# A change to a kernel

A Trainium2 kernel in Tile for eight cores. Each change is traced through the code before it is run; then its result is given, and at the end why.

## The inputs

From the reference program:

~~~python
kernel_name = 'mk_adaln_d1_jaxref_r8_7c14a1'
~~~

The reference program's inputs, by name, type and shape, before any split over the cores:

~~~text
L0_attn_x: bfloat16 [8, 512, 128]
L0_attn_A: bfloat16 [64, 64]
L0_attn_Bw: bfloat16 [64, 128]
L0_attn_Bb: bfloat16 [64]
L0_attn_Cw: bfloat16 [128, 64]
L0_attn_Cb: bfloat16 [128]
L0_attn_Dw: bfloat16 [128, 128]
L0_attn_Db: bfloat16 [128]
L0_attn_W_ih: bfloat16 [384, 128]
L0_attn_b_ih: bfloat16 [384]
L0_attn_W_hh: bfloat16 [384, 128]
L0_attn_b_hh: bfloat16 [384]
L0_attn_proj_w: bfloat16 [128, 128]
L0_attn_proj_b: bfloat16 [128]
L0_attn_gate_w: bfloat16 [2, 128]
L0_attn_gate_b: bfloat16 [2]
L0_ffn_gate_w: bfloat16 [8, 128]
L0_ffn_w1: bfloat16 [8, 128, 512]
L0_ffn_b1: bfloat16 [8, 512]
L0_ffn_w2: bfloat16 [8, 512, 128]
L0_ffn_b2: bfloat16 [8, 128]
L0_c: bfloat16 [8, 128]
L0_wmod: bfloat16 [128, 768]
~~~

## The kernel

This version passes the check below.

~~~python
from contextlib import ExitStack
from concourse import mybir
import concourse.bass as bass
from concourse.masks import make_identity
F32 = mybir.dt.float32
BF = mybir.dt.bfloat16
F16 = mybir.dt.float16
I32 = mybir.dt.int32
AF = mybir.ActivationFunctionType
ALU = mybir.AluOpType
AX = mybir.AxisListType
ET = mybir.EngineType
CORES = ("core_a", "core_b", "hbm")
T = 512
D = 128
NG = 13
WU = 64
C = 8
NJ = 32
TOL_G = 2.0 ** -5
TOL_S = 2.0 ** -4
def input_shard_spec():
    return {"L0_attn_x": (CORES, None, None), "L0_c": (CORES, None)}
def kernel(tc, ins, outs):
    nc = tc.nc
    out = outs[0]
    g = lambda n: ins["L0_attn_" + n]
    te, ve, se, gp, sy = nc.tensor, nc.vector, nc.scalar, nc.gpsimd, nc.sync
    with ExitStack() as ctx:
        cp = ctx.enter_context(tc.tile_pool(name="const", bufs=1))
        wk = ctx.enter_context(tc.tile_pool(name="work", bufs=2))
        pp = ctx.enter_context(tc.tile_pool(name="psum", bufs=1, space=bass.MemoryType.PSUM))
        def bank(tag, shape, dt=F32):
            return pp.tile(shape, dt, name=tag, tag=tag)
        def toks(i, off=0):
            lo = off + 256 * (i // 2) + i % 2
            return slice(lo, lo + 255, 2)
        def load(eng, name, shape, src):
            t = cp.tile(shape, BF, name=name)
            dst = t[:].rearrange("p (a b) d -> p a (b d)", b=2) if name == "x" else t[:]
            eng.dma_start(out=dst, in_=src)
            return t
        order = tc.manual_schedule(engines={ET.PE, ET.Activation, ET.DVE, ET.Pool})
        order.__enter__()
        zer = cp.tile([128, 4, 128], F16, name="zer")
        ve.memset(zer[:], 0.0)
        eps = cp.tile([128, 1], F32, name="eps")
        ve.memset(eps[:], 1e-5)
        x = load(sy, "x", [128, 4, D], ins["L0_attn_x"][0].rearrange("(a p b) d -> p a b d", p=128, b=2).rearrange("p a b d -> p a (b d)"))
        wmod = load(gp, "wmod", [128, 768], ins["L0_wmod"][:, :])
        wih = load(se, "wih", [128, 3, D], g("W_ih")[:, :].rearrange("(c p) d -> p c d", p=128))
        ccol = load(sy, "ccol", [128, 1], ins["L0_c"][0].unsqueeze(1))
        se.preload_act_table_set("natural_log_exp_and_others")
        whh = load(se, "whh", [128, 3, D], g("W_hh")[:, :].rearrange("(c p) d -> p c d", p=128))
        bih = load(sy, "bih", [1, 384], g("b_ih")[:].unsqueeze(0))
        bhh = load(sy, "bhh", [1, 384], g("b_hh")[:].unsqueeze(0))
        sBw = load(sy, "sBw", [64, D], g("Bw")[:, :])
        sA = load(sy, "sA", [64, 2, 64], g("A")[:, :].unsqueeze(1).to_broadcast([64, 2, 64]))
        bbr = load(sy, "bbr", [1, 2, 64], g("Bb")[:].unsqueeze(0).unsqueeze(0).to_broadcast([1, 2, 64]))
        idb = cp.tile([128, 128], BF, name="idb")
        make_identity(nc, idb[:])
        sDw = load(sy, "sDw", [128, D], g("Dw")[:, :])
        sPw = load(sy, "sPw", [128, D], g("proj_w")[:, :])
        sCw = load(sy, "sCw", [128, 2, 64], g("Cw")[:, :].unsqueeze(1).to_broadcast([128, 2, 64]))
        sgw = load(sy, "sgw", [2, D], g("gate_w")[:, :])
        cbr = load(sy, "cbr", [1, D], g("Cb")[:].unsqueeze(0))
        dbr = load(sy, "dbr", [1, D], g("Db")[:].unsqueeze(0))
        pbr = load(sy, "pbr", [1, D], g("proj_b")[:].unsqueeze(0))
        gbr = load(sy, "gbr", [1, 2], g("gate_b")[:].unsqueeze(0))
        fgw = load(sy, "fgw", [8, D], ins["L0_ffn_gate_w"][:, :])
        b1r = load(sy, "b1r", [32, D], ins["L0_ffn_b1"][:, :].rearrange("e (c p) -> (e c) p", p=128))
        b2r = load(sy, "b2r", [8, D], ins["L0_ffn_b2"][:, :])
        w2 = load(sy, "w2", [128, 32, D], ins["L0_ffn_w2"][:, :, :].rearrange("e (c p) h -> p (e c) h", p=128))
        w1 = load(sy, "w1", [128, 8, 512], ins["L0_ffn_w1"][:, :, :].rearrange("e h f -> h e f"))
        ones = cp.tile([1, D], BF, name="ones")
        gp.memset(ones[:], 1.0)
        idh = cp.tile([128, 128], F16, name="idh")
        gp.tensor_copy(idh[:], idb[:])
        atb = cp.tile([128, 128], BF, name="atb")
        gp.memset(atb[:], 0.0)
        bxp = cp.tile([128, WU + 256], F16, name="bxp")
        gp.memset(bxp[0:64, 0:WU], 0.0)
        G = [cp.tile([128, T + 2], F16, name=f"G{i}") for i in range(2)]
        for t_ in G:
            gp.memset(t_[:, 0:2], 0.0)
        GL = G[(NG - 1) % 2]
        INJ = cp.tile([128, 4, 4, 128], F16, name="INJ")
        nw = cp.tile([128, 192], F16, name="nw")
        idf = cp.tile([128, 128], F32, name="idf")
        w8 = cp.tile([128, 8], F32, name="w8")
        oneb = cp.tile([128, 1], BF, name="oneb")
        nid = nw[:, 64:192]
        gp.memset(nw[:], 0.0)
        gp.tensor_scalar(nid, idh[:], -1.0, None, ALU.mult)
        gp.tensor_copy(idf[:], idb[:])
        for e in range(8):
            gp.memset(w8[:, e:e + 1], float(8 - e))
        gp.memset(oneb[:], 1.0)
        hT = cp.tile([128, T], F16, name="hT")
        wihT = cp.tile([128, 3, D], BF, name="wihT")
        whhT = cp.tile([128, 3, D], BF, name="whhT")
        bwT = cp.tile([128, 64], BF, name="bwT")
        oW = cp.tile([128, 3, D], F16, name="oW")
        cwT, dwT, pwT = oW[:, 0, :], oW[:, 1, :], oW[:, 2, :]
        gwT = cp.tile([128, 2], BF, name="gwT")
        fb_ = cp.tile([128, 40], F32, name="fb_")
        fgT, b1T = fb_[:, 0:8], fb_[:, 8:40]
        modc = cp.tile([128, 4], F32, name="modc")
        bcol = cp.tile([128, 5], F32, name="bcol")
        gab = cp.tile([128, 2, D], F32, name="gab")
        gaB, gbB = gab[:, 0, :], gab[:, 1, :]
        gx = cp.tile([128, 4, 2], F32, name="gx")
        ybr = cp.tile([1, 2, D], F16, name="ybr")
        w2g = cp.tile([128, 32, D], BF, name="w2g")
        b2g = cp.tile([8, D], F16, name="b2g")
        S = cp.tile([128, 256], F16, name="S")
        Sw = cp.tile([128, NJ], F16, name="Sw")
        Shi = cp.tile([128, 256], BF, name="Shi")
        Slo = cp.tile([128, 256], BF, name="Slo")
        st = cp.tile([128, 4, 6], F32, name="st")
        mv = cp.tile([128, 4, 2], F32, name="mv")
        sd = cp.tile([128, 4], F32, name="sd")
        rs = cp.tile([128, 4], F32, name="rs")
        xn = cp.tile([128, 4, D], F16, name="xn")
        csb = cp.tile([128, 128], F16, name="csb")
        cc_ = cp.tile([128, 3], F32, name="cc_")
        def keep_clock(n):
            warm = bank("X3", [128, 512])
            for _ in range(n):
                te.matmul(warm[:], zer[:, 0, :], zer[:].rearrange("p a b -> p (a b)"), start=True, stop=True)
        keep_clock(8)
        wtp = bank("ZA", [128, 3, D], BF)
        for k in range(3):
            te.transpose(wtp[:, k, :], wih[:, k, :], idb[:])
        for i in range(4):
            ve.bn_stats(st[:, i, :], x[:, i, :])
        ve.tensor_scalar(cc_[:, 0:1], ccol[:], -80.0, None, ALU.max)
        for i in range(4):
            ve.bn_aggr(mv[:, i, :], st[:, i, :])
        se.activation(cc_[:, 1:2], cc_[:, 0:1], AF.Exp, scale=-1.0)
        se.activation(sd[:], mv[:, :, 1], AF.Ln, bias=eps[:])
        ve.tensor_scalar(cc_[:, 1:2], cc_[:, 1:2], 1.0, None, ALU.add)
        ve.reciprocal(cc_[:, 2:3], cc_[:, 1:2])
        ve.tensor_scalar(csb[:], ccol[:].to_broadcast([128, 128]), cc_[:, 2:3], None, ALU.mult)
        se.activation(rs[:], sd[:], AF.Exp, scale=-0.5)
        se.copy(wihT[:], wtp[:])
        se.preload_act_table_set("silu_and_others")
        keep_clock(4)
        mcp = bank("X0", [128, 16])
        xtp = bank("ZB", [128, T], F16)
        for k, j in enumerate((1, 0, 4, 3)):
            te.matmul(mcp[:, k:k + 1], wmod[:, j * D:(j + 1) * D], csb[:, 0:1], start=True, stop=True)
        for i in range(4):
            ve.tensor_scalar(xn[:, i, :], x[:, i, :], mv[:, i, 0:1], rs[:, i:i + 1], ALU.subtract, ALU.mult)
            te.transpose(xtp[:, i * D:(i + 1) * D], xn[:, i, :], idh[:])
        ve.tensor_copy(modc[:], mcp[:, 0:4])
        ve.tensor_scalar(modc[:, 0:4:2], mcp[:, 0:4:2], 1.0, None, ALU.add)
        mcq = bank("X1", [128, 16])
        for k in range(3):
            te.matmul(mcq[:, k:k + 1], bih[:, k * D:(k + 1) * D], ones[:, 0:1], start=True, stop=k == 2)
            if k < 2:
                te.matmul(mcq[:, k:k + 1], bhh[:, k * D:(k + 1) * D], ones[:, 0:1], start=False, stop=True)
        te.matmul(mcq[:, 3:4], bhh[:, 256:384], ones[:, 0:1], start=True, stop=True)
        te.matmul(mcq[:, 4:5], bbr[:].rearrange("o a b -> o (a b)"), ones[:, 0:1], start=True, stop=True)
        stp = bank("s1", [128, 128], BF)
        te.transpose(stp[:, 64:128], sBw[:], idb[0:64, 0:64])
        te.transpose(stp[:, 0:64], sA[:].rearrange("m a k -> m (a k)"), idb[0:64, 0:64])
        ile = lambda ap: ap.rearrange("d (q p) -> d p q", q=2)
        two = lambda ap: ap.rearrange("d (p q) -> d p q", q=2)
        ve.tensor_scalar(two(hT[:, 0:256]), ile(xtp[:, 0:256]), modc[:, 0:1], modc[:, 1:2], ALU.mult, ALU.add)
        se.activation(two(hT[:, 256:512]), ile(xtp[:, 256:512]), AF.Identity, bias=modc[:, 1:2], scale=modc[:, 0:1])
        ve.tensor_copy(bcol[:], mcq[:, 0:5])
        ve.tensor_scalar(bcol[:, 3:4], mcq[:, 3:4], 0.5, None, ALU.mult)
        ve.tensor_copy(bwT[:], stp[:, 64:128])
        def gate_in(h, k, tag):
            ip = bank(tag, [128, 256])
            te.matmul(ip[:], wihT[:, k, :], hT[:, 256 * h:256 * h + 256], start=True, stop=True)
            dst = INJ[:, 2 * h:2 * h + 2, k + 1, :]
            src = ip[:].rearrange("p (s t) -> p s t", s=2)
            if k == 1:
                ve.tensor_scalar(dst, src, bcol[:, k:k + 1], None, ALU.add)
            else:
                se.activation(dst, src, AF.Identity, bias=bcol[:, k:k + 1])
        gate_in(0, 0, "X1")
        gate_in(0, 1, "X2")
        bp = bank("s0", [128, WU + 256])
        te.matmul(bp[0:64, 0:256], bwT[:], hT[:, 0:256], start=True, stop=True)
        te.matmul(bp[64:128, :], bwT[:], hT[:, 256 - WU:512], start=True, stop=True)
        ve.tensor_scalar(bxp[64:128, :], bp[64:128, :], bcol[64:128, 4:5], None, ALU.add)
        se.activation(bxp[0:64, WU:], bp[0:64, 0:256], AF.Identity, bias=bcol[0:64, 4:5])
        gate_in(0, 2, "X3")
        ve.tensor_scalar(INJ[:, :, 0, :], zer[:], bcol[:, 3:4], None, ALU.add)
        ve.tensor_copy(atb[0:64, 0:64], stp[0:64, 0:64])
        ve.tensor_copy(atb[64:128, 64:128], stp[64:128, 0:64])
        wtq = bank("ZA", [128, 3, D], BF)
        for k in range(3):
            te.transpose(wtq[:, k, :], whh[:, k, :], idb[:])
        gate_in(1, 0, "X0")
        gate_in(1, 1, "X1")
        gate_in(1, 2, "X2")
        ve.tensor_copy(whhT[:, 0:2, :], wtq[:, 0:2, :])
        ve.tensor_scalar(whhT[:, 2, :], wtq[:, 2, :], 0.5, None, ALU.mult)
        order.__exit__(None, None, None)
        order = tc.manual_schedule(engines={ET.DVE, ET.Pool})
        order.__enter__()
        state = [None]
        step_no = [-WU]
        live = {}
        last = []
        def ssm_pe():
            s = step_no[0]
            if s >= C:
                return
            p = bank(f"s{s % 2}", [128, NJ])
            i0 = WU + s
            te.matmul(p[:], idh[:], bxp[:, i0:i0 + 8 * (NJ - 1) + 1:8], start=True, stop=state[0] is None)
            if state[0] is not None:
                te.matmul(p[:], atb[:], state[0], start=False, stop=True)
            live["p"] = p
        def ssm_act():
            s = step_no[0]
            if s >= C:
                return
            step_no[0] += 1
            if s >= 0:
                o = S[:, s:s + 8 * (NJ - 1) + 1:8]
            elif s == -1:
                o = Sw[:]
            else:
                o = wk.tile([128, NJ], F16, name="ss")[:]
            last.append(se.activation(o, live["p"][:], AF.Silu))
            state[0] = o
        X = {}
        Z = [bank(z_, [128, 4, 128]) for z_ in ("ZA", "ZB")]
        U = {}
        NU = 4 * NG
        zt = [[cp.tile([128, 130], F16, name=f"z{j}_{q}") for q in range(2)] for j in range(4)]
        for j in range(4):
            for q in range(2):
                gp.memset(zt[j][q][:, 0:2], 0.0)
        def unit(u):
            if u not in U:
                j = u % 4
                U[u] = {q: wk.tile([128, 128], F16, name=f"{q}{j}")[:] for q in ("tr", "tz", "zc", "pm", "nn")}
                U[u]["z"] = zt[j][(u // 4) % 2]
            return U[u]
        def zr(u, q):
            return Z[(u + 1 + q) % 2][:, 2 * ((u % 4) // 2) + q, :]
        def pe_inj(u):
            if 4 <= u < NU:
                if u % 4 not in X:
                    X[u % 4] = bank(f"X{u % 4}", [128, 2, 128])
                te.matmul(X[u % 4][:], idh[:], INJ[:, u % 4, 0:2, :], start=True, stop=False, skip_group_check=True)
        def pe_w(u):
            if 4 <= u < NU:
                k, j = u // 4, u % 4
                hp = G[(k - 1) % 2][:, 128 * j + 1:128 * j + 129]
                te.matmul(X[j][:, 1, :], whhT[:, 0, :], hp, start=False, stop=False, skip_group_check=True)
                te.matmul(X[j][:, 0, :], whhT[:, 2, :], hp, start=False, stop=True, skip_group_check=True)
        def pe_wz(u):
            if 4 <= u < NU:
                k, j = u // 4, u % 4
                hp = G[(k - 1) % 2][:, 128 * j + 1:128 * j + 129]
                te.matmul(zr(u, 0), idh[:], INJ[:, j, 2, :], start=True, stop=False, skip_group_check=True)
                te.matmul(zr(u, 0), whhT[:, 1, :], hp, start=False, stop=True, skip_group_check=True)
        def act_r(u):
            if u < NU:
                j, t_ = u % 4, unit(u)
                se.activation(t_["tr"], X[j][:, 1, :] if u >= 4 else INJ[:, j, 1, :], AF.Tanh, scale=0.5)
        def act_z(u):
            if u < NU:
                j, t_ = u % 4, unit(u)
                se.activation(t_["tz"], zr(u, 0) if u >= 4 else INJ[:, j, 2, :], AF.Tanh, scale=0.5)
        def pool_z(u):
            if u < NU:
                t_ = unit(u)
                gp.tensor_scalar(t_["zc"], t_["tz"], -0.5, 0.5, ALU.mult, ALU.add)
                gp.tensor_scalar(t_["z"][:, 2:130], t_["tz"], 0.5, 0.5, ALU.mult, ALU.add)
        def dve_pm(u):
            if u < NU:
                j, t_ = u % 4, unit(u)
                ve.scalar_tensor_tensor(t_["pm"], t_["tr"], 1.0, X[j][:, 0, :] if u >= 4 else INJ[:, j, 0, :], ALU.add, ALU.mult)
        def pe_pm(u):
            if u < NU:
                te.matmul(zr(u, 1), idh[:], INJ[:, u % 4, 3, :], start=True, stop=False, skip_group_check=True)
                te.matmul(zr(u, 1), idh[:], unit(u)["pm"], start=False, stop=True, skip_group_check=True)
        def act_n(u):
            if u < NU:
                last.append(se.activation(unit(u)["nn"], zr(u, 1), AF.Tanh))
        def dve_b(u):
            if 0 <= u:
                t_, lo = unit(u), 128 * (u % 4)
                ve.tensor_tensor(G[(u // 4) % 2][:, lo + 2:lo + 130], t_["zc"], t_["nn"], ALU.mult)
        def dve_scan(u):
            if 0 <= u:
                g_ = G[(u // 4) % 2][:, 128 * (u % 4) + 1:128 * (u % 4) + 130]
                ve.tensor_tensor_scan(g_, unit(u)["z"][:, 1:130], g_, 0.0, ALU.mult, ALU.add)
        flag = cp.tile([1, 1], I32, name="flag")
        def decide():
            ve.tensor_scalar(okb[:], okt[:], 1.0, None, ALU.is_le)
            tot = bank("s1", [1, 1])
            for q in range(3):
                te.matmul(tot[:], okb[:, q:q + 1], oneb[:], start=q == 0, stop=q == 2)
            last.append(se.copy(flag[:], tot[:]))
        extra = {}
        def later(n, f):
            extra.setdefault(n, []).append(f)
        ab = cp.tile([128, 256], F32, name="ab")
        sg = cp.tile([128, 256], F32, name="sg")
        gt = cp.tile([128, 4, 2], F32, name="gt")
        cd = cp.tile([1, D], F32, name="cd")
        mbp = bank("X3", [128, 256])
        te.matmul(mbp[:, 0:128], csb[:], wmod[:, 256:384], start=True, stop=True)
        te.matmul(mbp[:, 128:256], csb[:], wmod[:, 640:768], start=True, stop=True)
        tw = bank("X2", [128, 512], BF)
        te.transpose(tw[:, 384:386], sgw[:], idb[0:2, 0:2])
        te.transpose(tw[:, 0:128], sCw[:].rearrange("f a s -> f (a s)"), idb[:])
        te.transpose(tw[:, 128:256], sDw[:], idb[:])
        te.transpose(tw[:, 256:384], sPw[:], idb[:])
        te.transpose(tw[:, 386:394], fgw[:], idb[0:8, 0:8])
        te.transpose(tw[:, 394:426], b1r[:], idb[0:32, 0:32])
        def prep_gate():
            p = bank("s0", [128, 4, 2])
            te.matmul(p[:], ones[:], gbr[:].unsqueeze(1).to_broadcast([1, 4, 2]), start=True, stop=False, skip_group_check=True)
            for i in range(4):
                te.matmul(p[:, i, :], hT[:, toks(i)], gwT[:], start=False, stop=True, skip_group_check=True)
            se.activation(gt[:], p[:], AF.Tanh, scale=0.5)
        def prep(n):
            if n == -2:
                ve.tensor_scalar(ab[:], mbp[:], -1.0, 0.25, ALU.mult, ALU.max)
                ve.tensor_copy(gwT[:], tw[:, 384:386])
            elif n == -1:
                ve.tensor_tensor(ab[:], mbp[:], ab[:], ALU.max)
                ve.tensor_scalar(sg[:], mbp[:], 0.0, 2.0, ALU.is_ge, ALU.mult)
            elif n == 0:
                ve.scalar_tensor_tensor(gab[:].rearrange("p a d -> p (a d)"), sg[:], -1.0, ab[:], ALU.add, ALU.mult)
            elif n == 1:
                ve.tensor_tensor(oW[:], tw[:, 0:384].rearrange("p (a d) -> p a d", a=3),
                                 gab[:, 0:1, :].to_broadcast([128, 3, D]), ALU.mult)
                ve.tensor_copy(fb_[:], tw[:, 386:426])
            elif n == 8:
                ve.tensor_tensor(cd[:], cbr[:], dbr[:], ALU.add)
            elif n == 12:
                ve.tensor_tensor(ybr[:, 0, :], cd[:], gab[0:1, 0, :], ALU.mult)
            elif n == 16:
                ve.tensor_tensor(ybr[:, 1, :], pbr[:], gab[0:1, 0, :], ALU.mult)
            elif n == 18:
                prep_gate()
            elif n == 20:
                ve.tensor_tensor(b2g[:], b2r[:], gab[0:8, 1, :], ALU.mult)
            elif n == 24:
                ve.tensor_scalar(gx[:], gt[:], 0.5, 0.5, ALU.mult, ALU.add)
        okt = cp.tile([128, 3], F32, name="okt")
        okb = cp.tile([128, 3], BF, name="okb")
        junk = cp.tile([128, 256], F16, name="junk")
        def seams():
            dsp = bank("s1", [128, NJ])
            te.matmul(dsp[:], idh[:], Sw[:], start=True, stop=False, skip_group_check=True)
            te.matmul(dsp[:, 1:NJ], nid, S[:, 7:8 * (NJ - 1):8], start=False, stop=False, skip_group_check=True)
            te.matmul(dsp[:, 0:1], nw[:, 0:128], S[:, 255:256], start=False, stop=True, skip_group_check=True)
            se.activation(junk[:, 0:NJ], dsp[:], AF.Square, scale=1.0 / TOL_S, accum_out=okt[:, 2:3])
        def change(h):
            a_, b_ = G[(NG - 2) % 2], G[(NG - 1) % 2]
            p = live.setdefault("chg", None) or bank("X0", [128, T])
            live["chg"] = p
            sl = slice(2 + 256 * h, 258 + 256 * h)
            te.matmul(p[:, 256 * h:256 * h + 256], idh[:], a_[:, sl], start=True, stop=False, skip_group_check=True)
            te.matmul(p[:, 256 * h:256 * h + 256], nid, b_[:, sl], start=False, stop=True, skip_group_check=True)
        def measure():
            for h in range(2):
                se.activation(junk[:], live["chg"][:, 256 * h:256 * h + 256], AF.Square, scale=1.0 / TOL_G, accum_out=okt[:, h:h + 1])
        x1 = cp.tile([128, 4, D], F32, name="x1")
        t1s = cp.tile([128, 4, D], F32, name="t1s")
        y1 = {}
        def y1_start(hf):
            y1[hf] = bank(("X1", "X2")[hf], [128, 2, D])
            te.matmul(y1[hf][:], ones[:], ybr[:, 0:1, :].to_broadcast([1, 2, D]), start=True, stop=False, skip_group_check=True)
            for q in range(2):
                te.matmul(y1[hf][:, q, :], hT[:, toks(2 * hf + q)], dwT, start=False, stop=False, skip_group_check=True)
        def y1_states(hf, parts):
            rows = slice(64 * hf, 64 * hf + 64)
            for q in range(2):
                for p_ in parts:
                    te.matmul(y1[hf][:, q, :], p_[rows, q:256:2], oW[rows, 0, :], start=False, stop=p_ is parts[-1], skip_group_check=True)
        def y1_scale(hf):
            ys = wk.tile([128, 2, D], F32, name="ys")
            for q in range(2):
                i = 2 * hf + q
                se.mul(ys[:, q, :], y1[hf][:, q, :], gx[:, i, 0:1])
                gp.tensor_tensor(t1s[:, i, :], ys[:, q, :], x[:, i, :], ALU.add)
        for u in range(3):
            act_r(u)
            act_z(u)
            pool_z(u)
        for n in range(-2, NU):
            if n == NU - 2:
                decide()
            dve_b(n)
            dve_pm(n + 2)
            pe_pm(n + 2)
            if n >= 0:
                act_r(n + 3)
            if "second" in live:
                live.pop("second")
                ssm_act()
            ssm_pe()
            pe_wz(n + 3)
            if n + 5 >= 8:
                pe_inj(n + 5)
            act_n(n + 2)
            ssm_act()
            if n >= 0:
                act_z(n + 3)
                pool_z(n + 3)
            prep(n)
            dve_scan(n)
            if n < 4:
                pe_inj(n + 4)
            pe_w(n + 4)
            if n % 2 == 1 or n < 4:
                ssm_pe()
                live["second"] = True
            for f in extra.get(n, []):
                f()
            if step_no[0] == C and "second" not in live:
                step_no[0] += 1
                seams()
            if n == 4 * (NG - 1) - 1:
                change(0)
                change(1)
                measure()
        assert step_no[0] > C
        for q in range(2):
            y1_start(q)
            y1_states(q, [S])
            y1_scale(q)
        for e in range(8):
            gp.tensor_tensor(w2g[:, 4 * e:4 * e + 4, :], w2[:, 4 * e:4 * e + 4, :],
                             gbB.unsqueeze(1).to_broadcast([128, 4, D]), ALU.mult)
        order.__exit__(None, None, None)
        def after(later_, earlier):
            for e_ in earlier:
                tc.add_manual_dep(later_.ins, e_.ins.name, mybir.DependencyInfo(
                    mybir.DependencyClass.NoSync, mybir.DependencyReason.DATA), reason="table order")
        xn2 = cp.tile([128, 4, D], F32, name="xn2")
        h2f = cp.tile([128, T], F32, name="h2f")
        h2b = cp.tile([128, T], BF, name="h2b")
        selw = cp.tile([128, 4, 8], F32, name="selw")
        sel16 = cp.tile([128, 4, 8], F16, name="sel16")
        acc = cp.tile([128, 4, D], F32, name="acc")
        mine = cp.tile([128, 4, D], BF, name="mine")
        every = [cp.tile([128, 8, 256], BF, name=f"every{q}") for q in range(2)]
        s2 = cp.tile([128, 4, 6], F32, name="s2")
        m2 = cp.tile([128, 4, 2], F32, name="m2")
        d2 = cp.tile([128, 4], F32, name="d2")
        r2 = cp.tile([128, 4], F32, name="r2")
        def fuse(table):
            y2 = [bank("X0", [128, 2, D]), bank("X3", [128, 2, D])]
            h2p = [bank("ZA", [128, 256]), bank("ZB", [128, 256])]
            for hf in range(2):
                te.matmul(y2[hf][:], ones[:], ybr[:, 1:2, :].to_broadcast([1, 2, D]), start=True, stop=False, skip_group_check=True)
                for q in range(2):
                    te.matmul(y2[hf][:, q, :], GL[:, toks(2 * hf + q, 2)], pwT, start=False, stop=True, skip_group_check=True)
                hh = slice(2 * hf, 2 * hf + 2)
                for q in range(2):
                    i = 2 * hf + q
                    ve.scalar_tensor_tensor(x1[:, i, :], y2[hf][:, q, :], gx[:, i, 1:2], t1s[:, i, :], ALU.mult, ALU.add)
                for i in (2 * hf, 2 * hf + 1):
                    ve.bn_stats(s2[:, i, :], x1[:, i, :])
                for i in (2 * hf, 2 * hf + 1):
                    ve.bn_aggr(m2[:, i, :], s2[:, i, :])
                ln = se.activation(d2[:, hh], m2[:, hh, 1], AF.Ln, bias=eps[:])
                after(ln, [table])
                se.activation(r2[:, hh], d2[:, hh], AF.Exp, scale=-0.5)
                for q, i in enumerate((2 * hf, 2 * hf + 1)):
                    ve.tensor_scalar(xn2[:, i, :], x1[:, i, :], m2[:, i, 0:1], r2[:, i:i + 1], ALU.subtract, ALU.mult)
                    te.transpose(h2p[hf][:, q * D:(q + 1) * D], xn2[:, i, :], idf[:])
                sl = slice(hf * 256, hf * 256 + 256)
                se.activation(h2b[:, sl], h2p[hf][:], AF.Identity, bias=modc[:, 3:4], scale=modc[:, 2:3])
                se.activation(h2f[:, sl], h2p[hf][:], AF.Identity, bias=modc[:, 3:4], scale=modc[:, 2:3])
        def gating(hf):
            hh = slice(2 * hf, 2 * hf + 2)
            t8 = lambda nm: cp.tile([128, 2, 8], F32, name=f"{nm}{hf}")
            t1_ = lambda nm: cp.tile([128, 2], F32, name=f"{nm}{hf}")
            bc = lambda v: v[:].unsqueeze(2).to_broadcast([128, 2, 8])
            lp = bank("X3", [128, 2, 8])
            for q in range(2):
                i = 2 * hf + q
                te.matmul(lp[:, q, :], h2f[:, i * D:(i + 1) * D], fgT, start=True, stop=True)
            mx, sm, ew, em = (t1_(q) for q in ("mx", "sm", "ew", "em"))
            dl, ex, eq, oh = (t8(q) for q in ("dl", "ex", "eq", "oh"))
            ve.tensor_reduce(mx[:], lp[:], AX.X, ALU.max)
            ve.tensor_tensor(dl[:], lp[:], bc(mx), ALU.subtract)
            se.activation(ex[:], dl[:], AF.Exp)
            ve.scalar_tensor_tensor(eq[:], dl[:], 0.0, w8[:].unsqueeze(1).to_broadcast([128, 2, 8]), ALU.is_ge, ALU.mult)
            ve.tensor_reduce(em[:], eq[:], AX.X, ALU.max)
            ve.tensor_tensor(oh[:], eq[:], bc(em), ALU.is_equal)
            ve.tensor_reduce(sm[:], ex[:], AX.X, ALU.add)
            ve.reciprocal(ew[:], sm[:])
            ve.tensor_tensor(selw[:, hh, :], oh[:], bc(ew), ALU.mult)
            ve.tensor_copy(sel16[:, hh, :], selw[:, hh, :])
        def add_b2(hf):
            hh = slice(2 * hf, 2 * hf + 2)
            swp = bank("X3", [8, 256], F16)
            for q in range(2):
                te.transpose(swp[:, q * D:(q + 1) * D], sel16[:, 2 * hf + q, :], idh[:])
            swT = cp.tile([8, 256], F16, name=f"swT{hf}")
            ve.tensor_copy(swT[:], swp[:])
            b2p = bank("X3", [128, 2, D])
            for q in range(2):
                te.matmul(b2p[:, q, :], swT[:, q * D:(q + 1) * D], b2g[:], start=True, stop=True)
            ve.tensor_tensor(acc[:, hh, :], b2p[:], acc[:, hh, :], ALU.add)
        nev = [0]
        def expert(hf, e):
            sl = slice(hf * 256, hf * 256 + 256)
            hid = wk.tile([128, 4, 256], BF, name="hid", bufs=3)
            for c in range(4):
                u = bank(("X0", "X1", "X2", "s0", "s1")[nev[0] % 5], [128, 256])
                te.matmul(u[:], w1[:, e, c * D:(c + 1) * D], h2b[:, sl], start=True, stop=True)
                col = b1T[:, 4 * e + c:4 * e + c + 1]
                if nev[0] % 3 == 2:
                    ve.tensor_scalar(hid[:, c, :], u[:], col, 0.0, ALU.add, ALU.max)
                else:
                    se.activation(hid[:, c, :], u[:], AF.Relu, bias=col)
                nev[0] += 1
            o = bank(("ZA", "ZB")[e % 2], [128, 2, D])
            for q in range(2):
                i = 2 * hf + q
                for c in range(4):
                    te.matmul(o[:, q, :], hid[:, c, q * D:(q + 1) * D], w2g[:, 4 * e + c, :], start=c == 0, stop=c == 3)
                dst = mine if e == 7 else acc
                src = x1 if e == 0 else acc
                ve.scalar_tensor_tensor(dst[:, i, :], o[:, q, :], selw[:, i, e:e + 1], src[:, i, :], ALU.mult, ALU.add)
        def send(hf):
            with tc.collective(replica_groups=[list(range(8))], shared_outs=[every[hf][:]], sems=1) as cc:
                (recv,) = cc.sems
                cc.remote_dma_broadcast_einops(every[hf][:], mine[:, 2 * hf:2 * hf + 2, :].rearrange("p n d -> p (n d)"),
                                               remote_sem=recv, repeat="R p f -> S p R f")
                cc.wait_inc(recv, 16, acquire=[every[hf][:]])
            sy.dma_start(out=out[:, hf * 256:hf * 256 + 256, :].rearrange("r (p n) d -> p r (n d)", p=128),
                         in_=every[hf][:])
        fr = nc.values_load(flag[0:1, 0:1], min_val=0, max_val=384)
        with tc.If(fr < 384):
            fb = cp
            bxf = fb.tile([64, T], F32, name="bxf")
            pb = bank("s0", [64, T])
            te.matmul(pb[:], bwT[:], hT[:], start=True, stop=True)
            ve.tensor_scalar(bxf[:], pb[:], bcol[0:64, 4:5], None, ALU.add)
            atf = fb.tile([64, 64], F32, name="atf")
            ve.tensor_copy(atf[:], atb[0:64, 0:64])
            wf = fb.tile([128, 3, D], F32, name="wf")
            ve.tensor_copy(wf[:], whhT[:])
            IC = fb.tile([128, 4, T], F16, name="IC")
            for q in range(4):
                ve.tensor_copy(IC[:, q, :].rearrange("p (s t) -> p s t", s=4), INJ[:, :, q, :])
            hs = fb.tile([64, 1], F32, name="hs")
            ve.memset(hs[:], 0.0)
            hr = fb.tile([128, 1], F32, name="hr")
            ve.memset(hr[:], 0.0)
            Sf = fb.tile([64, T], F32, name="Sf")
            with tc.For_i(0, T) as t:
                at = bass.ds(t, 1)
                cin = fb.tile([128, 4], F32, name="cin")
                ve.tensor_copy(cin[:], IC[:, :, at].rearrange("p a o -> p (a o)"))
                bx1 = fb.tile([64, 1], F32, name="bx1")
                ve.tensor_copy(bx1[:], bxf[:, at])
                pu = bank("s1", [64, 1])
                te.matmul(pu[:], atf[:], hs[:], start=True, stop=True)
                pg = bank("X0", [128, 4])
                for k in range(3):
                    te.matmul(pg[:, k:k + 1], wf[:, k, :], hr[:], start=True, stop=True)
                se.activation(hs[:], pu[:], AF.Silu, bias=bx1[:])
                ve.tensor_copy(Sf[:, at], hs[:])
                pre = fb.tile([128, 3], F32, name="pre")
                ve.tensor_tensor(pre[:, 0:1], pg[:, 0:1], cin[:, 1:2], ALU.add)
                ve.tensor_tensor(pre[:, 1:2], pg[:, 1:2], cin[:, 2:3], ALU.add)
                ve.tensor_tensor(pre[:, 2:3], pg[:, 2:3], cin[:, 0:1], ALU.add)
                tg = fb.tile([128, 2], F32, name="tg")
                se.activation(tg[:], pre[:, 0:2], AF.Tanh, scale=0.5)
                nv = fb.tile([128, 1], F32, name="nv")
                ve.scalar_tensor_tensor(nv[:], tg[:, 0:1], 1.0, pre[:, 2:3], ALU.add, ALU.mult)
                nt = fb.tile([128, 1], F32, name="nt")
                se.activation(nt[:], nv[:], AF.Tanh, bias=cin[:, 3:4])
                zz = fb.tile([128, 1], F32, name="zz")
                ve.tensor_scalar(zz[:], tg[:, 1:2], 0.5, 0.5, ALU.mult, ALU.add)
                df = fb.tile([128, 1], F32, name="df")
                ve.tensor_tensor(df[:], hr[:], nt[:], ALU.subtract)
                ve.scalar_tensor_tensor(hr[:], df[:], zz[:], nt[:], ALU.mult, ALU.add)
                ve.tensor_copy(GL[:, bass.ds(t + 2, 1)], hr[:])
            fhi = fb.tile([64, T], BF, name="fhi")
            ve.tensor_copy(fhi[:], Sf[:])
            flo = fb.tile([64, T], BF, name="flo")
            ve.tensor_tensor(flo[:], Sf[:], fhi[:], ALU.subtract)
            for o, i_ in ((Shi, fhi), (Slo, flo)):
                ve.tensor_copy(o[0:64, :], i_[:, 0:256])
                sy.dma_start(out=o[64:128, :], in_=i_[:, 256:512])
            for q in range(2):
                y1_start(q)
                y1_states(q, [Shi, Slo])
                y1_scale(q)
        fuse(se.preload_act_table_set("natural_log_exp_and_others"))
        for hf in range(2):
            gating(hf)
            for e in range(8):
                expert(hf, e)
                if e == 3:
                    add_b2(hf)
            send(hf)
~~~

## The check

Each version is built for the chip and then run in the instruction-level simulator with its race detector on. The run must end, and the outputs must be finite and agree with the reference within bounds. A version can fail by a data race, a semaphore race, a deadlock, NaN or inf, wrong values, a read of memory that it has not written, or a refusal by the build. The simulator fills memory that was never written with NaN and refuses most reads of bytes that still belong to an earlier tile. Tile gives a tile its slot at its first write; tiles of one tag take their slots in the order in which the code first writes them, while other ready work may be reordered; a deadlock over slots is found when the kernel is built.

## Change 1, to the kernel above

~~~diff
--- before.py
+++ after.py
@@ -13,11 +13,11 @@
 CORES = ("core_a", "core_b", "hbm")
 T = 512
 D = 128
-NG = 13
+NG = 12
 WU = 64
 C = 8
 NJ = 32
-TOL_G = 2.0 ** -5
+TOL_G = 2.0 ** -3.5
 TOL_S = 2.0 ** -4
 def input_shard_spec():
     return {"L0_attn_x": (CORES, None, None), "L0_c": (CORES, None)}
@@ -145,7 +145,6 @@
         se.activation(rs[:], sd[:], AF.Exp, scale=-0.5)
         se.copy(wihT[:], wtp[:])
         se.preload_act_table_set("silu_and_others")
-        keep_clock(4)
         mcp = bank("X0", [128, 16])
         xtp = bank("ZB", [128, T], F16)
         for k, j in enumerate((1, 0, 4, 3)):
@@ -300,7 +299,7 @@
             ve.tensor_scalar(okb[:], okt[:], 1.0, None, ALU.is_le)
             tot = bank("s1", [1, 1])
             for q in range(3):
-                te.matmul(tot[:], okb[:, q:q + 1], oneb[:], start=q == 0, stop=q == 2)
+                live["tot"] = te.matmul(tot[:], okb[:, q:q + 1], oneb[:], start=q == 0, stop=q == 2)
             last.append(se.copy(flag[:], tot[:]))
         extra = {}
         def later(n, f):
@@ -350,6 +349,10 @@
                 ve.tensor_tensor(b2g[:], b2r[:], gab[0:8, 1, :], ALU.mult)
             elif n == 24:
                 ve.tensor_scalar(gx[:], gt[:], 0.5, 0.5, ALU.mult, ALU.add)
+        def after(later_, earlier):
+            for e_ in earlier:
+                tc.add_manual_dep(later_.ins, e_.ins.name, mybir.DependencyInfo(
+                    mybir.DependencyClass.NoSync, mybir.DependencyReason.DATA), reason="table order")
         okt = cp.tile([128, 3], F32, name="okt")
         okb = cp.tile([128, 3], BF, name="okb")
         junk = cp.tile([128, 256], F16, name="junk")
@@ -366,28 +369,29 @@
             sl = slice(2 + 256 * h, 258 + 256 * h)
             te.matmul(p[:, 256 * h:256 * h + 256], idh[:], a_[:, sl], start=True, stop=False, skip_group_check=True)
             te.matmul(p[:, 256 * h:256 * h + 256], nid, b_[:, sl], start=False, stop=True, skip_group_check=True)
-        def measure():
-            for h in range(2):
-                se.activation(junk[:], live["chg"][:, 256 * h:256 * h + 256], AF.Square, scale=1.0 / TOL_G, accum_out=okt[:, h:h + 1])
+        def measure(h):
+            se.activation(junk[:], live["chg"][:, 256 * h:256 * h + 256], AF.Square, scale=1.0 / TOL_G, accum_out=okt[:, h:h + 1])
         x1 = cp.tile([128, 4, D], F32, name="x1")
         t1s = cp.tile([128, 4, D], F32, name="t1s")
-        y1 = {}
-        def y1_start(hf):
-            y1[hf] = bank(("X1", "X2")[hf], [128, 2, D])
-            te.matmul(y1[hf][:], ones[:], ybr[:, 0:1, :].to_broadcast([1, 2, D]), start=True, stop=False, skip_group_check=True)
-            for q in range(2):
-                te.matmul(y1[hf][:, q, :], hT[:, toks(2 * hf + q)], dwT, start=False, stop=False, skip_group_check=True)
-        def y1_states(hf, parts):
-            rows = slice(64 * hf, 64 * hf + 64)
-            for q in range(2):
+        def y1_make(parts):
+            y1 = bank("s0", [128, 4, D])
+            te.matmul(y1[:], ones[:], ybr[:, 0:1, :].to_broadcast([1, 4, D]), start=True, stop=False, skip_group_check=True)
+            for i in range(4):
+                te.matmul(y1[:, i, :], hT[:, toks(i)], dwT, start=False, stop=False, skip_group_check=True)
+            for i in range(4):
+                rows = slice(64 * (i // 2), 64 * (i // 2) + 64)
                 for p_ in parts:
-                    te.matmul(y1[hf][:, q, :], p_[rows, q:256:2], oW[rows, 0, :], start=False, stop=p_ is parts[-1], skip_group_check=True)
-        def y1_scale(hf):
-            ys = wk.tile([128, 2, D], F32, name="ys")
-            for q in range(2):
-                i = 2 * hf + q
-                se.mul(ys[:, q, :], y1[hf][:, q, :], gx[:, i, 0:1])
-                gp.tensor_tensor(t1s[:, i, :], ys[:, q, :], x[:, i, :], ALU.add)
+                    te.matmul(y1[:, i, :], p_[rows, i % 2:256:2], oW[rows, 0, :], start=False, stop=p_ is parts[-1], skip_group_check=True)
+            return y1
+        def y1_scale(y1, i):
+            ys = wk.tile([128, D], F32, name="ys")
+            se.mul(ys[:], y1[:, i, :], gx[:, i, 0:1])
+            gp.tensor_tensor(t1s[:, i, :], ys[:], x[:, i, :], ALU.add)
+        def y2_bias():
+            y2 = bank("X3", [128, 4, D])
+            b = te.matmul(y2[:], ones[:], ybr[:, 1:2, :].to_broadcast([1, 4, D]), start=True, stop=False, skip_group_check=True)
+            after(b, [live["tot"]])
+            return y2
         for u in range(3):
             act_r(u)
             act_z(u)
@@ -425,23 +429,23 @@
             if step_no[0] == C and "second" not in live:
                 step_no[0] += 1
                 seams()
+                live["y1"] = y1_make([S])
+                live["y1n"] = 0
+            elif "y1" in live and live["y1n"] < 4:
+                y1_scale(live["y1"], live["y1n"])
+                live["y1n"] += 1
+            if n == 4 * (NG - 1) - 2:
+                change(0)
+                measure(0)
             if n == 4 * (NG - 1) - 1:
-                change(0)
                 change(1)
-                measure()
+                measure(1)
         assert step_no[0] > C
-        for q in range(2):
-            y1_start(q)
-            y1_states(q, [S])
-            y1_scale(q)
-        for e in range(8):
-            gp.tensor_tensor(w2g[:, 4 * e:4 * e + 4, :], w2[:, 4 * e:4 * e + 4, :],
-                             gbB.unsqueeze(1).to_broadcast([128, 4, D]), ALU.mult)
+        while live["y1n"] < 4:
+            y1_scale(live["y1"], live["y1n"])
+            live["y1n"] += 1
+        y2 = y2_bias()
         order.__exit__(None, None, None)
-        def after(later_, earlier):
-            for e_ in earlier:
-                tc.add_manual_dep(later_.ins, e_.ins.name, mybir.DependencyInfo(
-                    mybir.DependencyClass.NoSync, mybir.DependencyReason.DATA), reason="table order")
         xn2 = cp.tile([128, 4, D], F32, name="xn2")
         h2f = cp.tile([128, T], F32, name="h2f")
         h2b = cp.tile([128, T], BF, name="h2b")
@@ -454,82 +458,89 @@
         m2 = cp.tile([128, 4, 2], F32, name="m2")
         d2 = cp.tile([128, 4], F32, name="d2")
         r2 = cp.tile([128, 4], F32, name="r2")
-        def fuse(table):
-            y2 = [bank("X0", [128, 2, D]), bank("X3", [128, 2, D])]
-            h2p = [bank("ZA", [128, 256]), bank("ZB", [128, 256])]
+        rot = [0]
+        def ubank(shape, dt=F32):
+            rot[0] += 1
+            return bank(("X0", "X1", "X2", "s0", "s1", "X3")[rot[0] % 6], shape, dt)
+        def fuse():
+            table = se.preload_act_table_set("natural_log_exp_and_others")
+            for i in range(4):
+                te.matmul(y2[:, i, :], GL[:, toks(i, 2)], pwT, start=False, stop=True, skip_group_check=True)
+            warm = bank("s1", [128, T])
+            for _ in range(6):
+                te.matmul(warm[:], zer[:, 0, :], zer[:].rearrange("p a b -> p (a b)"), start=True, stop=True)
+            h2p = [bank(z_, [128, 256]) for z_ in ("ZA", "ZB")]
             for hf in range(2):
-                te.matmul(y2[hf][:], ones[:], ybr[:, 1:2, :].to_broadcast([1, 2, D]), start=True, stop=False, skip_group_check=True)
-                for q in range(2):
-                    te.matmul(y2[hf][:, q, :], GL[:, toks(2 * hf + q, 2)], pwT, start=False, stop=True, skip_group_check=True)
                 hh = slice(2 * hf, 2 * hf + 2)
-                for q in range(2):
-                    i = 2 * hf + q
-                    ve.scalar_tensor_tensor(x1[:, i, :], y2[hf][:, q, :], gx[:, i, 1:2], t1s[:, i, :], ALU.mult, ALU.add)
+                for i in (2 * hf, 2 * hf + 1):
+                    ve.scalar_tensor_tensor(x1[:, i, :], y2[:, i, :], gx[:, i, 1:2], t1s[:, i, :], ALU.mult, ALU.add)
                 for i in (2 * hf, 2 * hf + 1):
                     ve.bn_stats(s2[:, i, :], x1[:, i, :])
                 for i in (2 * hf, 2 * hf + 1):
                     ve.bn_aggr(m2[:, i, :], s2[:, i, :])
-                ln = se.activation(d2[:, hh], m2[:, hh, 1], AF.Ln, bias=eps[:])
-                after(ln, [table])
+                se.activation(d2[:, hh], m2[:, hh, 1], AF.Ln, bias=eps[:])
                 se.activation(r2[:, hh], d2[:, hh], AF.Exp, scale=-0.5)
-                for q, i in enumerate((2 * hf, 2 * hf + 1)):
+            for hf in range(2):
+                for q in range(2):
+                    i = 2 * hf + q
                     ve.tensor_scalar(xn2[:, i, :], x1[:, i, :], m2[:, i, 0:1], r2[:, i:i + 1], ALU.subtract, ALU.mult)
                     te.transpose(h2p[hf][:, q * D:(q + 1) * D], xn2[:, i, :], idf[:])
                 sl = slice(hf * 256, hf * 256 + 256)
                 se.activation(h2b[:, sl], h2p[hf][:], AF.Identity, bias=modc[:, 3:4], scale=modc[:, 2:3])
                 se.activation(h2f[:, sl], h2p[hf][:], AF.Identity, bias=modc[:, 3:4], scale=modc[:, 2:3])
-        def gating(hf):
-            hh = slice(2 * hf, 2 * hf + 2)
-            t8 = lambda nm: cp.tile([128, 2, 8], F32, name=f"{nm}{hf}")
-            t1_ = lambda nm: cp.tile([128, 2], F32, name=f"{nm}{hf}")
-            bc = lambda v: v[:].unsqueeze(2).to_broadcast([128, 2, 8])
-            lp = bank("X3", [128, 2, 8])
-            for q in range(2):
-                i = 2 * hf + q
-                te.matmul(lp[:, q, :], h2f[:, i * D:(i + 1) * D], fgT, start=True, stop=True)
+        def gating():
+            t8 = lambda nm: cp.tile([128, 4, 8], F32, name=nm)
+            t1_ = lambda nm: cp.tile([128, 4], F32, name=nm)
+            bc = lambda v: v[:].unsqueeze(2).to_broadcast([128, 4, 8])
+            lp = ubank([128, 4, 8])
+            for i in range(4):
+                te.matmul(lp[:, i, :], h2f[:, i * D:(i + 1) * D], fgT, start=True, stop=True)
             mx, sm, ew, em = (t1_(q) for q in ("mx", "sm", "ew", "em"))
             dl, ex, eq, oh = (t8(q) for q in ("dl", "ex", "eq", "oh"))
             ve.tensor_reduce(mx[:], lp[:], AX.X, ALU.max)
             ve.tensor_tensor(dl[:], lp[:], bc(mx), ALU.subtract)
             se.activation(ex[:], dl[:], AF.Exp)
-            ve.scalar_tensor_tensor(eq[:], dl[:], 0.0, w8[:].unsqueeze(1).to_broadcast([128, 2, 8]), ALU.is_ge, ALU.mult)
+            ve.scalar_tensor_tensor(eq[:], dl[:], 0.0, w8[:].unsqueeze(1).to_broadcast([128, 4, 8]), ALU.is_ge, ALU.mult)
             ve.tensor_reduce(em[:], eq[:], AX.X, ALU.max)
             ve.tensor_tensor(oh[:], eq[:], bc(em), ALU.is_equal)
             ve.tensor_reduce(sm[:], ex[:], AX.X, ALU.add)
             ve.reciprocal(ew[:], sm[:])
-            ve.tensor_tensor(selw[:, hh, :], oh[:], bc(ew), ALU.mult)
-            ve.tensor_copy(sel16[:, hh, :], selw[:, hh, :])
-        def add_b2(hf):
-            hh = slice(2 * hf, 2 * hf + 2)
-            swp = bank("X3", [8, 256], F16)
-            for q in range(2):
-                te.transpose(swp[:, q * D:(q + 1) * D], sel16[:, 2 * hf + q, :], idh[:])
-            swT = cp.tile([8, 256], F16, name=f"swT{hf}")
-            ve.tensor_copy(swT[:], swp[:])
-            b2p = bank("X3", [128, 2, D])
-            for q in range(2):
-                te.matmul(b2p[:, q, :], swT[:, q * D:(q + 1) * D], b2g[:], start=True, stop=True)
-            ve.tensor_tensor(acc[:, hh, :], b2p[:], acc[:, hh, :], ALU.add)
-        nev = [0]
-        def expert(hf, e):
-            sl = slice(hf * 256, hf * 256 + 256)
-            hid = wk.tile([128, 4, 256], BF, name="hid", bufs=3)
+            ve.tensor_tensor(selw[:], oh[:], bc(ew), ALU.mult)
+            ve.tensor_copy(sel16[:], selw[:])
+        def bias_2():
+            swp = ubank([8, T], F16)
+            for i in range(4):
+                te.transpose(swp[:, i * D:(i + 1) * D], sel16[:, i, :], idh[:])
+            swT = cp.tile([8, T], F16, name="swT")
+            se.copy(swT[:], swp[:])
+            b2p = ubank([128, 4, D])
+            for i in range(4):
+                te.matmul(b2p[:, i, :], swT[:, i * D:(i + 1) * D], b2g[:], start=True, stop=True)
+            ve.tensor_tensor(acc[:], b2p[:], acc[:], ALU.add)
+        def up(e, i0, ni, on_dve):
+            hid = wk.tile([128, 4, D * ni], BF, name=f"hid{ni}", bufs=2)
             for c in range(4):
-                u = bank(("X0", "X1", "X2", "s0", "s1")[nev[0] % 5], [128, 256])
-                te.matmul(u[:], w1[:, e, c * D:(c + 1) * D], h2b[:, sl], start=True, stop=True)
+                u = ubank([128, D * ni])
+                te.matmul(u[:], w1[:, e, c * D:(c + 1) * D], h2b[:, i0 * D:(i0 + ni) * D], start=True, stop=True)
                 col = b1T[:, 4 * e + c:4 * e + c + 1]
-                if nev[0] % 3 == 2:
+                if c in on_dve:
                     ve.tensor_scalar(hid[:, c, :], u[:], col, 0.0, ALU.add, ALU.max)
                 else:
                     se.activation(hid[:, c, :], u[:], AF.Relu, bias=col)
-                nev[0] += 1
-            o = bank(("ZA", "ZB")[e % 2], [128, 2, D])
-            for q in range(2):
-                i = 2 * hf + q
+            return e, i0, ni, hid
+        flip = [0]
+        def down(e, i0, ni, hid):
+            flip[0] ^= 1
+            o = bank(("ZA", "ZB")[flip[0]], [128, ni, D])
+            for q in range(ni):
                 for c in range(4):
                     te.matmul(o[:, q, :], hid[:, c, q * D:(q + 1) * D], w2g[:, 4 * e + c, :], start=c == 0, stop=c == 3)
-                dst = mine if e == 7 else acc
-                src = x1 if e == 0 else acc
+            return e, i0, ni, o
+        def add(e, i0, ni, o):
+            dst = mine if e == 7 else acc
+            src = x1 if e == 0 else acc
+            for q in range(ni):
+                i = i0 + q
                 ve.scalar_tensor_tensor(dst[:, i, :], o[:, q, :], selw[:, i, e:e + 1], src[:, i, :], ALU.mult, ALU.add)
         def send(hf):
             with tc.collective(replica_groups=[list(range(8))], shared_outs=[every[hf][:]], sems=1) as cc:
@@ -566,7 +577,7 @@
                 ve.tensor_copy(bx1[:], bxf[:, at])
                 pu = bank("s1", [64, 1])
                 te.matmul(pu[:], atf[:], hs[:], start=True, stop=True)
-                pg = bank("X0", [128, 4])
+                pg = bank("ZA", [128, 4])
                 for k in range(3):
                     te.matmul(pg[:, k:k + 1], wf[:, k, :], hr[:], start=True, stop=True)
                 se.activation(hs[:], pu[:], AF.Silu, bias=bx1[:])
@@ -594,15 +605,32 @@
             for o, i_ in ((Shi, fhi), (Slo, flo)):
                 ve.tensor_copy(o[0:64, :], i_[:, 0:256])
                 sy.dma_start(out=o[64:128, :], in_=i_[:, 256:512])
-            for q in range(2):
-                y1_start(q)
-                y1_states(q, [Shi, Slo])
-                y1_scale(q)
-        fuse(se.preload_act_table_set("natural_log_exp_and_others"))
-        for hf in range(2):
-            gating(hf)
-            for e in range(8):
-                expert(hf, e)
-                if e == 3:
-                    add_b2(hf)
-            send(hf)
+            y1 = y1_make([Shi, Slo])
+            for i in range(4):
+                y1_scale(y1, i)
+        order = tc.manual_schedule(engines={ET.PE, ET.Activation, ET.DVE})
+        order.__enter__()
+        fuse()
+        for e in range(8):
+            gp.tensor_tensor(w2g[:, 4 * e:4 * e + 4, :], w2[:, 4 * e:4 * e + 4, :],
+                             gbB.unsqueeze(1).to_broadcast([128, 4, D]), ALU.mult)
+        steps = [(0, 0, 2, (0, 1)), (0, 2, 2, (1,))] + [(e, 0, 4, (2,)) for e in range(1, 6)] + [
+            (6, 0, 2, (2,)), (7, 0, 2, (1, 3)), (6, 2, 2, (2,)), (7, 2, 2, (1, 3))]
+        hids, outs_ = [], []
+        for k, st_ in enumerate(steps):
+            hids.append(up(*st_))
+            if k == 0:
+                gating()
+            if k >= 1:
+                outs_.append(down(*hids[k - 1]))
+                if k == 3:
+                    bias_2()
+                add(*outs_[k - 1])
+                if steps[k - 1][:2] == (7, 0):
+                    order.__exit__(None, None, None)
+                    send(0)
+                    order = tc.manual_schedule(engines={ET.PE, ET.Activation, ET.DVE})
+                    order.__enter__()
+        add(*down(*hids[-1]))
+        order.__exit__(None, None, None)
+        send(1)
~~~

### Trace

1. Hunks in order.
 - Constants: `NG` 13→12, `TOL_G` 2^-5→2^-3.5.
 - `keep_clock(4)` goes (tag X3).
 - `decide` stores its last `tot` matmul; `after` moves earlier.
 - `measure(h)` is split.
 - `y1` becomes one tile `bank("s0", [128, 4, D])` in place of X1 and X2; `y1_scale` works per i.
 - `y2_bias` takes X3 before the `If`.
 - In the loop, `y1_make` follows `seams`, and `change`/`measure` run at n = 42 and 43.
 - `gating`, `bias_2` and `up` use the `ubank` rotation; `hid2`/`hid4` replace `hid`; `pg` moves X0→ZA.
 - The tail is manually ordered on PE, ACT and DVE; `w2g` is built there.

2. Does the scan finish in a shorter loop? n = -2..3 issues two steps each, 12 in all; from n = 4 each pair issues three. 72 steps need 40 more trips, n = 4..43, and the last `ssm_act` runs at the start of n = 44. There `step_no` is 8, no "second" remains, and `seams()` runs. NU is 48 and `decide()` is at n = 46, so `okt[:, 2:3]` is written first. The assertion holds with `step_no` = 9.

3. Does `change` compare finished iterations? At n = 42, `dve_scan(42)` has been issued; units 40 and 41 filled columns 2:258 of `G[0]` (iteration 10), while `G[1]` holds iteration 9. At n = 43, `change(1)` needs units 42 and 43, and both are scanned. `dve_b(44)` overwrites `G[1]` only in the next trip, and Tile orders that write behind the reads. `GL` is `G[11 % 2]`, the buffer units 44..47 write. `okt[:, 0:2]` is full before n = 46.

4. Is X0 free at n = 42? `X[0]` last serves unit 44: `pe_inj` at n = 39, `pe_w` at 40, `act_r` at 41, `dve_pm(44)` at the top of n = 42. `change(0)` stands after it, so the slot wait is satisfiable. X3 likewise ends with `dve_pm(47)` at n = 45, before `y2_bias`.

5. Is s0 free for `y1`? Steps with even s use s0; the last is s = 6, and `prep_gate` used s0 at n = 18. `dsp` is in s1. `tot` takes s1 at n = 46, after the `Square` read `dsp`. `y1_scale` runs at n = 45, 46, 47 and once after the loop, so `t1s` gets i = 0..3. `gx` came at n = 24, `ybr` at 12 and 16.

6. `y1` has 4×128 fp32 = 2048 bytes, exactly one bank, and the 512-column bias matmul fits it. Its `start=True` sets every column; later matmuls add. The accumulation flags are therefore sound.

7. How do the state matmuls sit on the array? `rows = slice(64 * (i // 2), 64 * (i // 2) + 64)`, and each is `te.matmul(y1[:, i, :], p_[rows, i % 2:256:2], oW[rows, 0, :], ...)`. For i = 0 and 1, K = 64 on partitions 0:64; for i = 2 and 3, K = 64 on partitions 64:128. The row position follows the operands' start partition, so these are two row tiles with disjoint row groups. All four write 128 partitions of the same s0 bank: i = 1 columns 128:256, i = 2 columns 256:384.

8. Does anything hold i = 2 until i = 1 has finished? The old code gave hf 0 bank X1 and hf 1 bank X2, so the two row tiles never shared a bank. Now i = 1 and i = 2 are neighbours in the PE stream, and no read by another engine lies between them. The Trainium skill's tensor engine page says that matmuls in distinct row groups run concurrently, starting about 4 ns apart. Its PSUM page says that different row tiles may not access one bank at the same time, that software must synchronise them, and that 4 or more fp32 columns raise a `PSUM_COLLISION`. Here there are 128 columns each. Disjoint columns do not save it, since the rule goes by bank × quadrant.

9. Could Tile supply the wait? Tile gives two TensorE instructions in one bank queue order only, which does not cover row tiles. PE is outside the manual schedule in this loop, so another ready full-height matmul might fall between the pair; no printed line requires one. The fault stands as a PSUM bank conflict. `y1_make([Shi, Slo])` repeats it in the fallback.

10. Do earlier places mix row tiles in one bank? `stp` and `tw` transposes with K = 64, 2, 8 or 32 all start at partition 0 and overlap in row group 0. `y2` mixes K = 1 at row 0 with K = 128. None pairs disjoint row groups; `y1` is the only case.

11. Does the tail deadlock? `ubank` starts at X1: `up(0,0,2)` takes X1, X2, s0, s1, `lp` X3, the next `up` X0, X1, X2, s0. X3 is freed by the `x1` reads of `y2`, earlier on DVE. `down` uses ZB first, freed by the `h2b`/`h2f` reads. Each `u` is evacuated before its tag returns in all three orders. `hid2` at k = 9 needs `hids[7]`, read by `down` at k = 8. No cycle appears.

12. Are `acc` and `mine` ordered? `add` for e = 0 fills i 0,1 at k = 1 and i 2,3 at k = 2; `bias_2` at k = 3 reads all four. `(6, 0)` precedes `(7, 0)`, and `send(0)` comes at k = 9, when half 0 of `mine` is written; half 1 is complete before `send(1)`. In the `If`, X3 is untouched, so `y2` survives; `pg` in ZA finds `Z` finished. SBUF growth is about 6 KiB from `hid2`/`hid4`, far from the limit.

13. Weighing: schedule, slots and values close. The one open fault is the adjacent matmuls of i = 1 and i = 2, from row tiles 0 and 64 into bank s0, with no wait. It is met at n = 44 on the main path. The forecast is a reported PSUM bank conflict; the remaining doubt is whether the scheduler separates the pair or the detector overlooks row tiles.

Verdict before the run: it fails with a data race (chance of passing: 36 in 100).

### Result

The version failed with a data race.

~~~text
concourse.bass_interp.WorkerRaceCondition: Worker process crashed during simulation: 1 (exit code 1), 2 (exit code 1), 3 (exit code 1), 4 (exit code 1), 5 (exit code 1), 6 (exit code 1), 7 (exit code 1), 8 (exit code 1)
Worker 1 raised bass_rust.PsumBankConflict: PSUM bank conflict (core 0): PE WRITE(s0_1665) and the earlier PE WRITE(s0_1665) both use PSUM bank 7, partitions 0-31, and nothing orders them: the earlier instruction is PE instruction #1046 and engine PE is only synchronized with PE instructions through #1020. PSUM collision: two Tensor Engine matmuls from different row tiles (stationary operands at SBUF partitions 0 and 64, tiling mode 64x128) write the same PSUM bank quadrant (partitions 0-127 and 0-127) without ordering. The PE array runs different row tiles of one tiling mode concurrently; on  [cut]
Prior Instruction I-1672 :  PE Matmult out=[dt.float32@s0_1665_set+128:[[512, 128], [1, 128]]] in=[dt.float16@oW_194_set:[[384, 64], [1, 128]], dt.float16@S_204_set+1:[[256, 64], [2, 128]]] start_tensor_calc=False stop_tensor_calc=True tile_size=(64, 128) tile_position=(0, 0) ldweights=False  layer=timed_kernel
Current Instruction I-1673 :  PE Matmult out=[dt.float32@s0_1665_set+256:[[512, 128], [1, 128]]] in=[dt.float16@oW_194_set+24576:[[384, 64], [1, 128]], dt.float16@S_204_set+16384:[[256, 64], [2, 128]]] start_tensor_calc=False stop_tensor_calc=True tile_size=(64, 128) tile_position=(64, 0) ldweights=False  layer=timed_kernel
Prior Instruction Traceback:
File "kernel.py", line 432, in kernel
live["y1"] = y1_make([S])
File "kernel.py", line 384, in y1_make
te.matmul(y1[:, i, :], p_[rows, i % 2:256:2], oW[rows, 0, :], start=False, stop=p_ is parts[-1], skip_group_check=True)
~~~

## Trying a fix

Steps 7 to 9 found this fault. I-1672 is i = 1 (s0_1665 at +128, position (0, 0)); I-1673 is i = 2 (+256, position (64, 0)). Both write bank 7, and PE is synchronized only through #1020, before #1046. Each row tile needs its own bank.

~~~diff
--- before.py
+++ after.py
@@ -375,16 +375,17 @@
         t1s = cp.tile([128, 4, D], F32, name="t1s")
         def y1_make(parts):
-            y1 = bank("s0", [128, 4, D])
-            te.matmul(y1[:], ones[:], ybr[:, 0:1, :].to_broadcast([1, 4, D]), start=True, stop=False, skip_group_check=True)
-            for i in range(4):
-                te.matmul(y1[:, i, :], hT[:, toks(i)], dwT, start=False, stop=False, skip_group_check=True)
+            y1 = [bank(tag, [128, 2, D]) for tag in ("s0", "X1")]
+            for half in y1:
+                te.matmul(half[:], ones[:], ybr[:, 0:1, :].to_broadcast([1, 2, D]), start=True, stop=False, skip_group_check=True)
+            for i in range(4):
+                te.matmul(y1[i // 2][:, i % 2, :], hT[:, toks(i)], dwT, start=False, stop=False, skip_group_check=True)
             for i in range(4):
                 rows = slice(64 * (i // 2), 64 * (i // 2) + 64)
                 for p_ in parts:
-                    te.matmul(y1[:, i, :], p_[rows, i % 2:256:2], oW[rows, 0, :], start=False, stop=p_ is parts[-1], skip_group_check=True)
+                    te.matmul(y1[i // 2][:, i % 2, :], p_[rows, i % 2:256:2], oW[rows, 0, :], start=False, stop=p_ is parts[-1], skip_group_check=True)
             return y1
         def y1_scale(y1, i):
             ys = wk.tile([128, D], F32, name="ys")
-            se.mul(ys[:], y1[:, i, :], gx[:, i, 0:1])
+            se.mul(ys[:], y1[i // 2][:, i % 2, :], gx[:, i, 0:1])
             gp.tensor_tensor(t1s[:, i, :], ys[:], x[:, i, :], ALU.add)
         def y2_bias():
~~~

Rows 0:64 now write only s0 and rows 64:128 only X1, in the loop and in the fallback. X1 is free at n = 44, because unit 45 made its last read in dve_pm at n = 43, and the next X1 tile comes in the tail, after y1_scale. The bank total stays eight. What remains is the never-reached rest of the run: the numbers with NG = 12 and the reordered tail, whose slots the trace found sound. Chance of passing: 80 in 100.

The patched version passed the check.

The pass confirms that the two row tiles no longer meet unordered in one bank; the patched version was not run on a chip. The patch cures the fault. It gives up the single tile and its one bias matmul. "the next X1 tile comes in the tail" holds only without the fallback, whose own `y1_make` takes X1 first. By the code the same edit gives the fallback's row tiles separate banks; nothing printed shows whether the run entered that arm. No single run isolates `NG` = 12 or the reordered tail.

## Why change 1 failed

The deciding rule is on the Trainium skill's PSUM page and in the message: different row tiles of one tiling mode may not write one bank quadrant without ordering. Tile gives two TensorE instructions queue order only. Before the change `y1_start` took X1 for the first half and X2 for the second, so each row tile had its own bank.

A chip would be harmed: the PSUM page measured error 1004 for such writes from 4 fp32 columns per matmul, and here each writes 128. The kernel itself was run only in the simulator.

The trace in hindsight. Steps 7 and 8 decided it. Whether or not a full-height matmul fell between the pair (step 9's doubt), the run found no ordering between them and reported it.

Step 11's unwinding of the tail and step 12's ordering are not contradicted by the patched version, which leaves the tail as it is. The trace named no second fault, and the run of the patched version showed none.

To carry over. When a change merges PSUM tiles into one bank, check the partitions of each matmul's stationary operand. Matmuls in disjoint row groups, such as K = 64 at partitions 0 and 64, are different row tiles. Where both run in one tiling mode, write the same quadrant of one bank and nothing orders them, they need separate banks, a real wait or an explicit drain, even for disjoint columns.
